# Filler matmuls in the TensorE start-up sequence to keep the array clock warm

A Trainium2 kernel in raw Bass, reviewed for correctness before it was run.

## The reference

~~~python
import numpy as np
import jax
import jax.numpy as jnp
def _softmax(x, axis=-1):
    return jax.nn.softmax(x, axis=axis)
def _gelu(x):
    return jax.nn.gelu(x, approximate=True)
def _silu(x):
    return jax.nn.silu(x)
def _sigmoid(x):
    return jax.nn.sigmoid(x)
def _layernorm(x, axis=-1, eps=1e-5):
    m = jnp.mean(x, axis=axis, keepdims=True)
    v = jnp.var(x, axis=axis, keepdims=True)
    return (x - m) / jnp.sqrt(v + eps)
def _scatter_add(tgt, idx, src, axis=0):
    return tgt.at[idx].add(src)
def _segment_sum(src, seg, n):
    return jax.ops.segment_sum(src, seg, n)
kernel_name = 'mk_adj_preln_d2_adj_512_219ef6'
def setup_inputs(seed: int = 0):
    np.random.seed(seed)
    _w = jnp.asarray
    def _rec_inputs():
        import jax
        import jax.numpy as jnp
        _gk = jax.random.key(seed)
        x = 7.22e-05 + 1 * jax.random.normal(jax.random.fold_in(_gk, 1), (128, 128, 512), jnp.float32)
        _w = (1.0 + jnp.arange(128, dtype=jnp.float32)) ** -0.5
        _w = _w / _w.mean()
        _pij = jnp.clip(0.0625 * _w[:, None] * _w[None, :], 0.0, 1.0)
        _a = jax.random.uniform(jax.random.fold_in(_gk, 2), (128, 128, 128)) < _pij
        _a = jnp.logical_or(_a, jnp.swapaxes(_a, -1, -2))
        _a = jnp.logical_or(_a, jnp.eye(128, dtype=bool))
        _af = _a.astype(jnp.float32)
        _af = _af * jax.random.uniform(jax.random.fold_in(_gk, 3), (128, 128, 128), jnp.float32, 0.05, 1)
        adj = _af
        return x, adj
    x, adj = _rec_inputs()
    def _L0_gnn_setup():
        import jax, jax.numpy as jnp
        import numpy as np
        B, N, F_IN, F_OUT = (8, 2048, 512, 512)
        key = jax.random.key(seed)
        k1, k2, k3, k4 = jax.random.split(key, 4)
        X = jax.random.normal(k1, (B, N, F_IN), dtype=jnp.float32)
        A = jax.random.uniform(k2, (B, N, N), dtype=jnp.float32)
        bound = 1.0 / np.sqrt(F_IN)
        W = jax.random.uniform(k3, (F_IN, F_OUT), dtype=jnp.float32, minval=-bound, maxval=bound)
        b = jax.random.uniform(k4, (F_OUT,), dtype=jnp.float32, minval=-bound, maxval=bound)
        return {'X': X, 'A': A, 'W': W, 'b': b}
    _L0_gnn_all = _L0_gnn_setup()
    _L0_gnn_in = {k: v for k, v in _L0_gnn_all.items() if k in ('W', 'b', )}
    del _L0_gnn_all
    def _L1_gnn_setup():
        import jax, jax.numpy as jnp
        import numpy as np
        EPS_LN = 1e-05
        def hypergraph_conv(x, adj, W, b):
            N, C, _ = adj.shape
            H = (adj != 0).astype(x.dtype)
            w = adj.reshape(N, -1)[:, :C]
            xw = jnp.einsum('ncd,hd->nch', x, W)
            Dn = jnp.einsum('nce,ne->nc', H, w)
            Dn = jnp.where(Dn > 0, 1.0 / Dn, 0.0)
            Be = H.sum(axis=1)
            Be = jnp.where(Be > 0, 1.0 / Be, 0.0)
            m = Be[:, :, None] * jnp.einsum('nce,nch->neh', H, xw)
            out = Dn[:, :, None] * jnp.einsum('nce,neh->nch', H, m)
            return out + b
        def layer_norm(x, g, b):
            mu = jnp.mean(x, axis=-1, keepdims=True)
            var = jnp.var(x, axis=-1, keepdims=True)
            return (x - mu) * jax.lax.rsqrt(var + EPS_LN) * g + b
        key = jax.random.key(seed)
        ks = jax.random.split(key, 4)
        N, C, Din, Dh, Dout = (16, 1024, 512, 1024, 512)
        x = jax.random.normal(ks[0], (N, C, Din), dtype=jnp.float32)
        adj = jax.random.uniform(ks[1], (N, C, C), dtype=jnp.float32, minval=0.1, maxval=1.0)
        W1 = jax.random.normal(ks[2], (Dh, Din), dtype=jnp.float32) * (1.0 / np.sqrt(Din))
        b1 = jnp.zeros((Dh,), dtype=jnp.float32)
        gamma = jnp.ones((Dh,), dtype=jnp.float32)
        beta = jnp.zeros((Dh,), dtype=jnp.float32)
        W2 = jax.random.normal(ks[3], (Dout, Dh), dtype=jnp.float32) * (1.0 / np.sqrt(Dh))
        b2 = jnp.zeros((Dout,), dtype=jnp.float32)
        return {'x': x, 'adj': adj, 'W1': W1, 'b1': b1, 'gamma': gamma, 'beta': beta, 'W2': W2, 'b2': b2}
    _L1_gnn_all = _L1_gnn_setup()
    _L1_gnn_in = {k: v for k, v in _L1_gnn_all.items() if k in ('W1', 'b1', 'gamma', 'beta', 'W2', 'b2', )}
    del _L1_gnn_all
    return {
        "x": x,
        "adj": adj,
        "L0_gnn_W": _L0_gnn_in["W"],
        "L0_gnn_b": _L0_gnn_in["b"],
        "L1_gnn_W1": _L1_gnn_in["W1"],
        "L1_gnn_b1": _L1_gnn_in["b1"],
        "L1_gnn_gamma": _L1_gnn_in["gamma"],
        "L1_gnn_beta": _L1_gnn_in["beta"],
        "L1_gnn_W2": _L1_gnn_in["W2"],
        "L1_gnn_b2": _L1_gnn_in["b2"],
    }
def reference(x, adj, L0_gnn_W, L0_gnn_b, L1_gnn_W1, L1_gnn_b1, L1_gnn_gamma, L1_gnn_beta, L1_gnn_W2, L1_gnn_b2):
    import jax
    import jax.numpy as jnp
    def _L0_gnn_ref(X, A, W, b):
        import jax, jax.numpy as jnp
        import numpy as np
        B, N, F_IN, F_OUT = (8, 2048, 512, 512)
        A_hat = A + jnp.eye(A.shape[-1], dtype=A.dtype)
        d_inv_sqrt = A_hat.sum(axis=-1) ** (-0.5)
        L = A_hat * d_inv_sqrt[:, :, None] * d_inv_sqrt[:, None, :]
        x = X @ W + b
        return jnp.einsum('bij,bjf->bif', L, x)
    def _L1_gnn_ref(x, adj, W1, b1, gamma, beta, W2, b2):
        import jax, jax.numpy as jnp
        import numpy as np
        EPS_LN = 1e-05
        def hypergraph_conv(x, adj, W, b):
            N, C, _ = adj.shape
            H = (adj != 0).astype(x.dtype)
            w = adj.reshape(N, -1)[:, :C]
            xw = jnp.einsum('ncd,hd->nch', x, W)
            Dn = jnp.einsum('nce,ne->nc', H, w)
            Dn = jnp.where(Dn > 0, 1.0 / Dn, 0.0)
            Be = H.sum(axis=1)
            Be = jnp.where(Be > 0, 1.0 / Be, 0.0)
            m = Be[:, :, None] * jnp.einsum('nce,nch->neh', H, xw)
            out = Dn[:, :, None] * jnp.einsum('nce,neh->nch', H, m)
            return out + b
        def layer_norm(x, g, b):
            mu = jnp.mean(x, axis=-1, keepdims=True)
            var = jnp.var(x, axis=-1, keepdims=True)
            return (x - mu) * jax.lax.rsqrt(var + EPS_LN) * g + b
        h = jax.nn.relu(hypergraph_conv(x, adj, W1, b1))
        h = layer_norm(h, gamma, beta)
        y = hypergraph_conv(h, adj, W2, b2)
        return y + x
    h = jnp.maximum(_layernorm(x, axis=-1), 0.0)
    x = x + _L0_gnn_ref(h, adj, L0_gnn_W, L0_gnn_b)
    h = jnp.maximum(_layernorm(x, axis=-1), 0.0)
    x = x + _L1_gnn_ref(h, adj, L1_gnn_W1, L1_gnn_b1, L1_gnn_gamma, L1_gnn_beta, L1_gnn_W2, L1_gnn_b2)
    return x
_drawn_inputs = setup_inputs
def setup_inputs(seed=0):
    import zlib
    import numpy as np
    out = dict(_drawn_inputs(seed))
    spreads = {'L1_gnn_b1': (0.0, 0.1),
     'L1_gnn_gamma': (1.0, 0.2),
     'L1_gnn_beta': (0.0, 0.1),
     'L1_gnn_b2': (0.0, 0.322)}
    factors = {}
    for name, (base, spread) in spreads.items():
        noise = np.random.default_rng([zlib.crc32(name.encode()), seed]).standard_normal(out[name].shape)
        drawn = base * np.exp(spread * noise) if base else spread * noise
        out[name] = jnp.asarray(drawn.astype(out[name].dtype))
    for name, factor in factors.items():
        out[name] = (out[name] * factor).astype(out[name].dtype)
    return out
~~~

## The kernel before

This version passed the check below.

Parts that the change does not touch are left out, as marked.

~~~python
import concourse.bass as bass
from concourse import mybir
from contextlib import ExitStack
def kernel_body(
    nc: bass.Bass,
    x: bass.AP,
    adj: bass.AP,
    W: bass.AP,
    b: bass.AP,
    W1T: bass.AP,
    b1: bass.AP,
    gamma: bass.AP,
    beta: bass.AP,
    W2T: bass.AP,
    b2: bass.AP,
    out: bass.AP,
):
    F32, F16, BF16, I32 = mybir.dt.float32, mybir.dt.float16, mybir.dt.bfloat16, mybir.dt.int32
    ALU = mybir.AluOpType
    ACT = mybir.ActivationFunctionType
    AX = mybir.AxisListType
    NG, N, DIN = x.shape
    DH = W1T.shape[1]
    CH = 512
    KI, KH = DIN // 128, DH // 128
    NP = NG // 2
    HK = KI // 2
    STEADY_FROM, STEADY_TO = 4, NP - 16
    EARLY = 4
    QW = HK * 128
    EPS = 1e-5
    TINY = 1.1754944e-38
    A_SCALE = 2.0 ** 8
    G_SCALE = 2.0 ** 11
    X_SCALE = 2.0 ** 11
    P_SCALE = 2.0 ** 8
    H_SCALE = 2.0 ** 10
    WR_SCALE = 2.0 ** 11
    T1_SCALE = 2.0 ** 2
    Y_EVAC = 2.0 ** -14
    T1_EVAC = T1_SCALE / (P_SCALE * X_SCALE)
    U_EVAC = 2.0 ** -14
    W_TOP = 2.0 ** 14
    C_UNDO = (1.0 / (A_SCALE * G_SCALE ** 2 * Y_EVAC), WR_SCALE / T1_SCALE, WR_SCALE / (P_SCALE * H_SCALE * U_EVAC))
# ... lines 45 to 47 left out
    with ctx:
        def sb(name, shape, dt=F32):
            return ctx.enter_context(nc.sbuf_tensor(name, shape, dt))
        def sem(name):
            return ctx.enter_context(nc.semaphore(name))
        raw_w0, raw_w1 = sb("raw_w0", [128, KI, DIN]), sb("raw_w1", [128, KI, DH])
        raw_t1, raw_w2 = sb("raw_t1", [128, 4, HK, CH]), sb("raw_w2", [128, KH, DIN])
        w0h, w0l = sb("w0h", [128, KI, DIN], F16), sb("w0l", [128, KI, DIN], F16)
        w1h, w1l = sb("w1h", [128, 7, HK, CH], F16), sb("w1l", [128, 7, HK, CH], F16)
        w2h, w2l = sb("w2h", [128, KH, DIN], F16), sb("w2l", [128, KH, DIN], F16)
        gam, bet = sb("gam", [128, KH]), sb("bet", [128, KH])
        bet_wide = sb("bet_wide", [128, KH, 128])
# ... lines 60 to 66 left out
        ident, ident_a = sb("ident", [128, 128]), sb("ident_a", [128, 128])
        ones_wide = sb("ones_wide", [128, 128])
        neg_half, eps_t = sb("neg_half", [128, 4]), sb("eps_t", [128, 2])
        adj_t = sb("adj_t", [128, 3, 2, N])
        rs, cnt = sb("rs", [128, 2, 2]), sb("cnt", [128, 2, 2])
        ahat = sb("ahat", [128, 2, N])
        A_H = sb("A_H", [128, 2, 2, 3, N], F16)
        A_HT = sb("A_HT", [128, 3, 2, 3, N], F16)
        WT = sb("WT", [128, 2, NG], F16)
        cm, inv_t = sb("cm", [128, 2, 2]), sb("inv_t", [128, 2, 2])
        HB = sb("HB", [128, 2, 2, 2, N + 2], F16)
        P_hi, P_lo = sb("P_hi", [128, 4, 2, N], F16), sb("P_lo", [128, 4, 2, N], F16)
        q, qdn = sb("q", [128, 2, 2]), sb("qdn", [128, 2, 2])
        dm, ri = sb("dm", [128, 2]), sb("ri", [128, 2])
# ... lines 81 to 85 left out
        h0 = sb("h0", [128, 2, DIN])
        h0_hi, h0_lo = sb("h0_hi", [128, 2, DIN], F16), sb("h0_lo", [128, 2, DIN], F16)
        h0T_hi, h0T_lo = sb("h0T_hi", [128, 2, DIN], F16), sb("h0T_lo", [128, 2, DIN], F16)
        x1 = sb("x1", [128, 4, DIN])
        raw1, st1 = sb("raw1", [128, 2, 6]), sb("st1", [128, 2, 2, 2])
        u1, sc1, nm1 = sb("u1", [128, 2]), sb("sc1", [128, 2, 2]), sb("nm1", [128, 2, 2])
        xh = sb("xh", [128, 2, DIN])
        xh_hi, xh_lo = sb("xh_hi", [128, 2, DIN], F16), sb("xh_lo", [128, 2, DIN], F16)
        tS = sb("tS", [128, 8, QW])
        th, tl = sb("th", [128, 7, QW], F16), sb("tl", [128, 7, QW], F16)
        hsum, nmu, ssq = sb("hsum", [128, 2, 2]), sb("nmu", [128, 2, 2]), sb("ssq", [128, 2, 2])
        u2, sc2, nm2 = sb("u2", [128, 2]), sb("sc2", [128, 2, 2]), sb("nm2", [128, 2, 2])
        base = sb("base", [128, 6, DIN])
        y = raw_w0[:, 0:2, :]
        yh = raw_w0[:, 2, :].bitcast(F16).rearrange("p (g f) -> p g f", g=2)
        yl = raw_w0[:, 3, :].bitcast(F16).rearrange("p (g f) -> p g f", g=2)
        zh = raw_w1
        hnT_hi = raw_t1[:, 0:2, :, :].rearrange("p t k f -> p (t k f)").bitcast(F16).rearrange("p (g f) -> p g f", g=4)
        hnT_lo = raw_t1[:, 2:4, :, :].rearrange("p t k f -> p (t k f)").bitcast(F16).rearrange("p (g f) -> p g f", g=4)
        out_t = raw_w2[:, 0:2, :]
        uh = raw_w2[:, 2, :].bitcast(F16).rearrange("p (g f) -> p g f", g=2)
        ul = raw_w2[:, 3, :].bitcast(F16).rearrange("p (g f) -> p g f", g=2)
        hn_hi = bet_wide[:, 0:4, :].rearrange("p k r -> p (k r)").bitcast(F16)
        hn_lo = bet_wide[:, 4:8, :].rearrange("p k r -> p (k r)").bitcast(F16)
        vq = raw_w2[:, 4:6, :]
        sq_scrap = raw_w2[:, 6:8, :].rearrange("p k f -> p (k f)")
        x1b = b_all
        HB_hi, HB_lo = HB[:, 0, :, :, :], HB[:, 1, :, :, :]
        w_rows = base[:, 5, 0:N]
        w_halves = base[:, 5, N:2 * N].bitcast(F16).rearrange("p (h c) -> p h c", h=2)
        gram = tS[:, 0:2, 0:N + 1]
        def bank(name):
            return ctx.enter_context(nc.psum_tensor(name, [128, CH], F32))
        ps_e, ps_u, ps_x, ps_y, ps_z = bank("ps_e"), bank("ps_u"), bank("ps_x"), bank("ps_y"), bank("ps_z")
        ps_t, ps_y2, ps_p = bank("ps_t"), bank("ps_y2"), bank("ps_p")
        ps_pp = ps_p[:, :].rearrange("p (g c) -> p g c", g=2)
        GR = (ps_x[:, 0:N], ps_z[:, 0:N])
        SS = (ps_y2[:, 0:N + 1], ps_y2[:, N + 1:2 * N + 1], ps_u[:, 0:KH])
        s_const = sem("consts_built")
        s_bsc = sem("b_scaled")
        s_small, s_b, s_rows = sem("gamma_beta_loaded"), sem("b_loaded"), sem("b1_b2_loaded")
# ... lines 127 to 131 left out
        IN_PSUM, SUMMED, MAGNITUDE, UNROUNDED = 1, 2, 3, 4
# ... lines 133 to 183 left out
        def u_bank(g):
            return ps_e if g > NG - 4 and (NG - g) % 2 else ps_u
        def done(eng, s, n):
            if n > 0:
# ... lines 188 to 303 left out
            do_st(NG - 29); do_ldA(NP - 3); do_ldX(NG - 16); do_tr0h(NG - 18); do_tr0h(NG - 17); do_tr0l(NG - 18)
            do_tr0l(NG - 17); do_trh(NG - 26); do_st(NG - 28); do_trl(NG - 26); do_trA(NP - 7); do_ldX(NG - 15)
            do_trh(NG - 25); do_trl(NG - 25); do_st(NG - 27); do_ldA(NP - 2); do_ldX(NG - 14); do_tr0h(NG - 16)
            do_tr0h(NG - 15); do_tr0l(NG - 16); do_tr0l(NG - 15); do_trh(NG - 24); do_st(NG - 26); do_trl(NG - 24)
            do_trA(NP - 6); do_ldX(NG - 13); do_trh(NG - 23); do_trl(NG - 23); do_st(NG - 25); do_ldX(NG - 12)
            do_ldA(NP - 1); do_tr0h(NG - 14); do_tr0h(NG - 13); do_tr0l(NG - 14); do_tr0l(NG - 13); do_st(NG - 24)
            do_trh(NG - 22); do_trA(NP - 5); do_ldX(NG - 11); do_trl(NG - 22); do_st(NG - 23); do_trh(NG - 21)
            do_ldX(NG - 10); do_trl(NG - 21); do_tr0h(NG - 12); do_tr0h(NG - 11); do_tr0l(NG - 12); do_tr0l(NG - 11)
            do_trA(NP - 4); do_ldX(NG - 9); do_trh(NG - 20); do_trl(NG - 20); do_tr0h(NG - 10); do_st(NG - 22)
            do_ldX(NG - 8); do_trh(NG - 19); do_tr0h(NG - 9); do_tr0l(NG - 10); do_st(NG - 21); do_ldX(NG - 7)
            do_trl(NG - 19); do_tr0l(NG - 9); do_trA(NP - 3); do_tr0h(NG - 8); do_tr0l(NG - 8); do_st(NG - 20)
            do_ldX(NG - 6); do_trh(NG - 18); do_trl(NG - 18); do_tr0h(NG - 7); do_tr0l(NG - 7); do_trh(NG - 17)
            do_st(NG - 19); do_ldX(NG - 5); do_trl(NG - 17); do_tr0h(NG - 6); do_tr0l(NG - 6); do_trh(NG - 16)
            do_trl(NG - 16); do_trA(NP - 2); do_st(NG - 18); do_ldX(NG - 4); do_trh(NG - 15); do_tr0h(NG - 5)
            do_tr0l(NG - 5); do_st(NG - 17); do_ldX(NG - 3); do_trl(NG - 15); do_tr0h(NG - 4); do_tr0l(NG - 4)
            do_trh(NG - 14); do_trl(NG - 14); do_st(NG - 16); do_st(NG - 15); do_trh(NG - 13); do_ldX(NG - 2)
            do_trl(NG - 13); do_tr0h(NG - 3); do_tr0l(NG - 3); do_trA(NP - 1); do_st(NG - 14); do_trh(NG - 12)
            do_ldX(NG - 1); do_trl(NG - 12); do_st(NG - 13); do_trh(NG - 11); do_trl(NG - 11); do_tr0h(NG - 2)
            do_tr0l(NG - 2); do_trh(NG - 10); do_st(NG - 12); do_trl(NG - 10); do_trh(NG - 9); do_tr0h(NG - 1)
            do_trl(NG - 9); do_st(NG - 11); do_tr0l(NG - 1); do_trh(NG - 8); do_trl(NG - 8); do_st(NG - 10)
            do_trh(NG - 7); do_st(NG - 9); do_trl(NG - 7); do_st(NG - 8); do_trh(NG - 6); do_trl(NG - 6)
            do_trh(NG - 5); do_st(NG - 7); do_trl(NG - 5); do_st(NG - 6); do_trh(NG - 4); do_trl(NG - 4)
            do_trh(NG - 3); do_trl(NG - 3); do_st(NG - 5); do_trh(NG - 2); do_trl(NG - 2); do_st(NG - 4)
            do_st(NG - 3); do_trh(NG - 1); do_trl(NG - 1); do_st(NG - 2); do_st(NG - 1)
            for g in (NG - 2, NG - 1):
                landed(sp, s_st, g)
        @block.tensor
        def _(pe):
            def aggregate(ps, lhs_hi, lhs_lo, rhs_hi, rhs_lo):
                for j in range(KI):
                    f = slice(j * 128, (j + 1) * 128)
                    pe.matmul(ps[:, f], lhs_hi[:, f], rhs_hi, start=True, stop=False)
                    pe.matmul(ps[:, f], lhs_hi[:, f], rhs_lo, start=False, stop=False)
                    mm = pe.matmul(ps[:, f], lhs_lo[:, f], rhs_hi, start=False, stop=True)
                return mm
            def with_weights(ps, t_hi, t_lo, w_hi_, w_lo_, blocks, first=None, low=None):
                for n, (t, w) in enumerate(((t_hi, w_hi_), (t_hi, w_lo_), (t_lo, w_hi_))):
                    if low is not None and n == 2:
                        landed(pe, *low)
                    for j in range(blocks):
                        if first is not None and n < 2:
                            pe.wait_ge(first[n], j + 1)
                        mm = pe.matmul(ps, t[:, j * 128:(j + 1) * 128], w[:, j, :],
                                       start=(n == 0 and j == 0), stop=(n == 2 and j == blocks - 1))
                return mm
            def quarter(ps, p, t_at, w_at, begins):
                if p == 0:
                    pe.wait_ge(s_wh[1], w_at + 1)
                    pe.wait_ge(s_wl[1], w_at + 1)
                for n, (t, w) in enumerate(((th, w1h), (th, w1l), (tl, w1h))):
                    for j in range(HK):
                        mm = pe.matmul(ps[:, :], t[:, t_at - 1, j * 128:(j + 1) * 128], w[:, w_at, j, :],
                                       start=(begins and n == 0 and j == 0), stop=(n == 2 and j == HK - 1),
                                       skip_group_check=True)
                return mm
            def gram_of_weight(n, raw, blocks):
                for j in blocks:
                    block_landed(pe, n, j)
                    upper = raw[:, j, :].bitcast(BF16).rearrange("p (c two) -> p c two", two=2)[:, :, 1]
                    last = raw.shape[2] // 128 - 1
                    for c in range(last + 1):
                        cols = slice(c * 128, (c + 1) * 128)
                        mm = pe.matmul(GR[n], upper[:, cols], upper[:, cols], start=(j == 0 and c == 0),
                                       stop=(j == KI - 1 and c == last))
                    if j == KI - 1:
                        mm.then_inc(s_gram[n], 1)
            def weight_sum(n, part):
                if n == 2:
                    pe.wait_ge(s_wsq, KH)
                else:
                    pe.wait_ge(s_diag[n], 1)
                if n == 0:
                    pe.wait_ge(s_bsq, 1)
                if n == 1:
                    pe.wait_ge(s_wst[0], SUMMED)
                pe.wait_ge(s_const, 3)
                pe.matmul(SS[n], ones_wide[:, :], part, start=True, stop=True).then_inc(s_wst[n], 1)
            def beta_row(blocks):
                pe.wait_ge(s_betw, 1)
                pe.wait_ge(s_wst[0], SUMMED)
                pe.wait_ge(s_wst[1], SUMMED)
                for j in blocks:
                    block_landed(pe, 2, j)
                    mm = pe.matmul(ps_y2[:, :], bet_wide[:, j, :], raw_w2[:, j, :], start=(j == 0), stop=(j == KH - 1))
                if blocks[-1] == KH - 1:
                    mm.then_inc(s_vps, 1)
            def spread(ps, lhs_hi, lhs_lo, rhs_hi, rhs_lo):
                pe.matmul(ps, lhs_hi, rhs_hi, start=True, stop=False)
                pe.matmul(ps, lhs_hi, rhs_lo, start=False, stop=False)
                return pe.matmul(ps, lhs_lo, rhs_hi, start=False, stop=True)
            def do_P(p):
                landed(pe, s_tra, p)
                pe.wait_ge(s_hbl, 2 * p + 2)
                pe.wait_ge(s_wr, p + 1)
                done(pe, s_pl, p)
                done(pe, s_dn, p)
                for j in (0, 1):
                    H_T = A_HT[:, p % 3, j, 2, :]
                    pe.matmul(ps_pp[:, j, 0:N + 1], H_T, HB_hi[:, p % 2, j, 0:N + 1], start=True, stop=False)
                    mm = pe.matmul(ps_pp[:, j, 0:N + 1], H_T, HB_lo[:, p % 2, j, 0:N + 1], start=False, stop=True)
                mm.then_inc(s_p, 1)
            def do_Y0(g):
                landed(pe, s_tr0h, g)
                done(pe, s_x1, g - 1 if g < EARLY + 1 else g)
                with_weights(y_bank(g)[:, :], h0T_hi[:, g % 2, :], h0T_lo[:, g % 2, :], w0h, w0l, KI,
                             first=(s_wh[0], s_wl[0]) if g == 0 else None, low=(s_tr0l, g)).then_inc(s_y0, 1)
            def do_Z0(g):
                p, j = g // 2, g % 2
                landed(pe, s_tra, p)
                pe.wait_ge(s_yh, g + 1)
                pe.wait_ge(s_yl, g + 1)
                spread(y_bank(g)[:, :], A_HT[:, p % 3, j, 0, :], A_HT[:, p % 3, j, 1, :], yh[:, j, :], yl[:, j, :])\
                    .then_inc(s_ay, 1)
            def do_T1(g):
                p, j = g // 2, g % 2
                pe.wait_ge(s_xhh, p + 1)
                pe.wait_ge(s_xhl, p + 1)
                pe.wait_ge(s_pl, p + 1)
                done(pe, s_tf, g)
                aggregate(ps_t, xh_hi[:, j, :], xh_lo[:, j, :], P_hi[:, p % 4, j, :], P_lo[:, p % 4, j, :]).then_inc(s_t1, 1)
            def do_M1(p):
                pe.wait_ge(s_tha, p + 1)
                pe.wait_ge(s_tla, p + 1)
                done(pe, s_z4, p)
                quarter(ps_x, p, A11, B11, True).then_inc(s_m1, 1)
            def do_M5(p):
                pe.wait_ge(s_ths, p + 1)
                pe.wait_ge(s_tls, p + 1)
                done(pe, s_z3, p)
                quarter(ps_z, p, S1, T1W, True).then_inc(s_m5, 1)
            def do_M2(p):
                pe.wait_ge(s_tla, p + 1)
                done(pe, s_z2, p)
                if p == 0:
                    pe.wait_ge(s_x1, EARLY)
                quarter(ps_y, p, A12, B21, True).then_inc(s_m2, 1)
            def do_M6(p):
                pe.wait_ge(s_tls, p + 1)
                pe.wait_ge(s_z1, p + 1)
                quarter(ps_x, p, S2, T2W, False).then_inc(s_m6, 1)
            def do_M3(p):
                pe.wait_ge(s_z5, p + 1)
                quarter(ps_z, p, S4, B22, False).then_inc(s_m3, 1)
            def do_M7(p):
                pe.wait_ge(s_z6, p + 1)
                quarter(ps_x, p, S3, T3W, False).then_inc(s_m7, 1)
            def do_M4(p):
                pe.wait_ge(s_z7, p + 1)
                quarter(ps_x, p, A22, T4W, False).then_inc(s_m4, 1)
            def do_U(g):
                landed(pe, s_trh, g)
                done(pe, s_ul, g - 1 if g > NG - 4 else g)
                if g == NG - 3:
                    pe.wait_ge(s_x1, NG)
                if g == 0:
                    pe.wait_ge(s_wst[2], SUMMED)
                with_weights(u_bank(g)[:, :], hnT_hi[:, g % 4, :], hnT_lo[:, g % 4, :], w2h, w2l, KH,
                             first=(s_wh[2], s_wl[2]) if g == 0 else None, low=(s_trl, g)).then_inc(s_u, 1)
            def do_Y2(g):
                p, j = g // 2, g % 2
                pe.wait_ge(s_ul, g + 1)
                done(pe, s_out, g)
                if g == 0:
                    pe.wait_ge(s_v, 1)
                spread(ps_y2[:, :], P_hi[:, p % 4, j, :], P_lo[:, p % 4, j, :], uh[:, j, :], ul[:, j, :]).then_inc(s_y2, 1)
            gram_of_weight(0, raw_w0, range(0, 4))
            weight_sum(0, gram[:, 0, 0:N + 1])
            do_P(0)
            gram_of_weight(1, raw_w1, range(0, 4))
            do_Y0(0); do_Y0(1)
            weight_sum(1, gram[:, 1, 0:N])
            do_Z0(0); do_P(1); do_Z0(1); do_Y0(2)
            weight_sum(2, wsq[:, 0:KH])
            do_Y0(3); do_Z0(2)
            beta_row(range(0, 2))
            do_T1(0); do_Z0(3)
            beta_row(range(2, 4))
            beta_row(range(4, 6))
            do_P(2); do_T1(1)
            beta_row(range(6, 8))
            do_Y0(4); do_M1(0); do_Z0(4); do_M2(0); do_M5(0); do_Y0(5); do_M6(0); do_M3(0); do_T1(2); do_M7(0)
            do_Z0(5); do_T1(3); do_M4(0); do_Y0(6); do_M1(1); do_P(3); do_M2(1); do_Z0(6); do_M6(1); do_Y0(7)
            do_M5(1); do_M3(1); do_M7(1); do_Z0(7); do_M4(1); do_Y0(8); do_T1(4); do_T1(5); do_Z0(8); do_U(0)
            do_Y0(9); do_M1(2); do_U(1); do_Z0(9); do_M6(2); do_P(4); do_Y2(0); do_T1(6); do_M5(2); do_M7(2)
            do_Y0(10); do_M4(2); do_Y2(1); do_T1(7); do_M2(2); do_Z0(10); do_M3(2); do_Y0(11); do_P(5); do_U(2)
            do_M1(3); do_T1(8); do_Z0(11); do_M2(3); do_U(3); do_M6(3); do_Y2(2); do_M5(3); do_M7(3); do_Y0(12)
            do_Y2(3); do_M4(3); do_M3(3); do_Z0(12); do_T1(9); do_U(4)
            for k in range(STEADY_FROM, STEADY_TO):
                do_M1(k); do_Y0(2 * k + 5); do_U(2 * k - 3); do_M6(k); do_Y2(2 * k - 4); do_P(k+2); do_T1(2 * k + 2)
                do_M7(k); do_Z0(2 * k + 5); do_M5(k); do_Y0(2 * k + 6); do_Y2(2 * k - 3); do_M3(k); do_M4(k)
                do_M2(k); do_T1(2 * k + 3); do_U(2 * k - 2); do_Z0(2 * k + 6)
            do_M1(NP - 16); do_Y0(NG - 27); do_U(NG - 35); do_M6(NP - 16); do_Y2(NG - 36); do_P(NP - 14)
            do_T1(NG - 30); do_M7(NP - 16); do_Z0(NG - 27); do_M5(NP - 16); do_Y0(NG - 26); do_Y2(NG - 35)
            do_M3(NP - 16); do_M4(NP - 16); do_M2(NP - 16); do_T1(NG - 29); do_U(NG - 34); do_Z0(NG - 26)
            do_M1(NP - 15); do_Y0(NG - 25); do_U(NG - 33); do_M6(NP - 15); do_Y2(NG - 34); do_P(NP - 13)
            do_T1(NG - 28); do_M7(NP - 15); do_Z0(NG - 25); do_M5(NP - 15); do_Y0(NG - 24); do_Y2(NG - 33)
            do_M3(NP - 15); do_M4(NP - 15); do_M2(NP - 15); do_T1(NG - 27); do_U(NG - 32); do_Z0(NG - 24)
            do_M1(NP - 14); do_Y0(NG - 23); do_U(NG - 31); do_M6(NP - 14); do_Y2(NG - 32); do_P(NP - 12)
            do_T1(NG - 26); do_M7(NP - 14); do_Z0(NG - 23); do_M5(NP - 14); do_Y0(NG - 22); do_Y2(NG - 31)
            do_M3(NP - 14); do_M4(NP - 14); do_M2(NP - 14); do_T1(NG - 25); do_U(NG - 30); do_Z0(NG - 22)
            do_M1(NP - 13); do_Y0(NG - 21); do_U(NG - 29); do_M6(NP - 13); do_Y2(NG - 30); do_P(NP - 11)
            do_T1(NG - 24); do_M7(NP - 13); do_Z0(NG - 21); do_M5(NP - 13); do_Y0(NG - 20); do_Y2(NG - 29)
            do_M3(NP - 13); do_M4(NP - 13); do_M2(NP - 13); do_T1(NG - 23); do_U(NG - 28); do_Z0(NG - 20)
            do_M1(NP - 12); do_Y0(NG - 19); do_U(NG - 27); do_M6(NP - 12); do_Y2(NG - 28); do_P(NP - 10)
            do_T1(NG - 22); do_M7(NP - 12); do_Z0(NG - 19); do_M5(NP - 12); do_Y0(NG - 18); do_Y2(NG - 27)
            do_M3(NP - 12); do_M4(NP - 12); do_M2(NP - 12); do_T1(NG - 21); do_U(NG - 26); do_Z0(NG - 18)
            do_M1(NP - 11); do_Y0(NG - 17); do_U(NG - 25); do_M6(NP - 11); do_Y2(NG - 26); do_P(NP - 9)
            do_T1(NG - 20); do_M7(NP - 11); do_Z0(NG - 17); do_M5(NP - 11); do_Y0(NG - 16); do_Y2(NG - 25)
            do_M3(NP - 11); do_M4(NP - 11); do_M2(NP - 11); do_T1(NG - 19); do_Z0(NG - 16); do_U(NG - 24)
            do_Y0(NG - 15); do_M1(NP - 10); do_U(NG - 23); do_M6(NP - 10); do_Y2(NG - 24); do_P(NP - 8)
            do_T1(NG - 18); do_M7(NP - 10); do_Z0(NG - 15); do_Y2(NG - 23); do_M5(NP - 10); do_Y0(NG - 14)
            do_M3(NP - 10); do_P(NP - 7); do_M4(NP - 10); do_M2(NP - 10); do_Z0(NG - 14); do_T1(NG - 17)
            do_U(NG - 22); do_Y0(NG - 13); do_M1(NP - 9); do_T1(NG - 16); do_M5(NP - 9); do_M6(NP - 9)
            do_Z0(NG - 13); do_M3(NP - 9); do_Y0(NG - 12); do_U(NG - 21); do_Y2(NG - 22); do_Z0(NG - 12)
            do_M7(NP - 9); do_Y0(NG - 11); do_Y2(NG - 21); do_M4(NP - 9); do_M2(NP - 9); do_Z0(NG - 11)
            do_T1(NG - 15); do_U(NG - 20); do_Y0(NG - 10); do_M1(NP - 8); do_P(NP - 6); do_T1(NG - 14)
            do_U(NG - 19); do_M6(NP - 8); do_Y2(NG - 20); do_Z0(NG - 10); do_M7(NP - 8); do_M5(NP - 8)
            do_Y0(NG - 9); do_Y2(NG - 19); do_M3(NP - 8); do_M4(NP - 8); do_M2(NP - 8); do_Z0(NG - 9)
            do_T1(NG - 13); do_U(NG - 18); do_Y0(NG - 8); do_M1(NP - 7); do_U(NG - 17); do_M6(NP - 7)
            do_Y2(NG - 18); do_P(NP - 5); do_Z0(NG - 8); do_T1(NG - 12); do_M7(NP - 7); do_Y0(NG - 7)
            do_Y2(NG - 17); do_M5(NP - 7); do_M2(NP - 7); do_T1(NG - 11); do_M3(NP - 7); do_Z0(NG - 7)
            do_M4(NP - 7); do_U(NG - 16); do_Y0(NG - 6); do_M1(NP - 6); do_U(NG - 15); do_M6(NP - 6); do_Y2(NG - 16)
            do_T1(NG - 10); do_M7(NP - 6); do_M5(NP - 6); do_Y2(NG - 15); do_Z0(NG - 6); do_M3(NP - 6)
            do_M4(NP - 6); do_Y0(NG - 5); do_M2(NP - 6); do_P(NP - 4); do_T1(NG - 9); do_U(NG - 14); do_T1(NG - 8)
            do_M1(NP - 5); do_U(NG - 13); do_M6(NP - 5); do_Y2(NG - 14); do_P(NP - 3); do_Z0(NG - 5); do_M7(NP - 5)
            do_Y0(NG - 4); do_Y2(NG - 13); do_M5(NP - 5); do_M2(NP - 5); do_T1(NG - 7); do_M3(NP - 5); do_M4(NP - 5)
            do_P(NP - 2); do_U(NG - 12); do_M1(NP - 4); do_M2(NP - 4); do_U(NG - 11); do_M6(NP - 4); do_Y2(NG - 12)
            do_T1(NG - 6); do_Z0(NG - 4); do_M5(NP - 4); do_M7(NP - 4); do_Y0(NG - 3); do_Y2(NG - 11); do_M4(NP - 4)
            do_M3(NP - 4); do_T1(NG - 5); do_U(NG - 10); do_P(NP - 1); do_Z0(NG - 3); do_M1(NP - 3); do_Y0(NG - 2)
            do_U(NG - 9); do_Z0(NG - 2); do_M6(NP - 3); do_Y0(NG - 1); do_M7(NP - 3); do_Y2(NG - 10); do_M5(NP - 3)
            do_Y2(NG - 9); do_T1(NG - 4); do_M3(NP - 3); do_T1(NG - 3); do_Z0(NG - 1); do_M4(NP - 3); do_M2(NP - 3)
            do_U(NG - 8); do_M1(NP - 2); do_M2(NP - 2); do_Y2(NG - 8); do_U(NG - 7); do_M6(NP - 2); do_T1(NG - 2)
            do_M5(NP - 2); do_Y2(NG - 7); do_M7(NP - 2); do_M3(NP - 2); do_M4(NP - 2); do_T1(NG - 1); do_U(NG - 6)
            do_M1(NP - 1); do_M2(NP - 1); do_M5(NP - 1); do_M6(NP - 1); do_Y2(NG - 6); do_U(NG - 5); do_M7(NP - 1)
            do_M3(NP - 1); do_Y2(NG - 5); do_M4(NP - 1); do_U(NG - 4); do_U(NG - 3); do_Y2(NG - 4); do_Y2(NG - 3)
            do_U(NG - 2); do_U(NG - 1); do_Y2(NG - 2); do_Y2(NG - 1)
        @block.scalar
        def _(act):
            def square_sum_gamma(blocks):
                act.wait_ge(s_small, 2 * 16)
                for j in blocks:
                    block_landed(act, 2, j)
                    act.activation(w2h[:, j, :], raw_w2[:, j, :], ACT.Square, scale=gam[:, j:j + 1],
                                   accum_out=wsq[:, j:j + 1]).then_inc(s_wsq, 1)
            def split_hi(n, raw, hi, blocks):
                act.wait_ge(s_gsc if n == 2 else s_wsc[n], 1)
                for j in blocks:
                    act.activation(hi[:, j, :], raw[:, j, :], ACT.Copy,
                                   scale=gsc[:, j:j + 1] if n == 2 else wsc[:, n:n + 1]).then_inc(s_wh[n], 1)
            def split_hi_w1(places):
                act.wait_ge(s_wsc[1], 1)
                for k in places:
                    quarter, sums = w1_quarter(k)
                    done(act, s_wsums, sums)
                    act.activation(w1h[:, k, :, :], quarter, ACT.Copy, scale=wsc[:, 1:2]).then_inc(s_wh[1], 1)
            def square_sum_b():
                act.wait_ge(s_b, 16)
                act.activation(b_sc[:, :], b_all[:, :], ACT.Square, scale=128.0 ** -0.5,
                               accum_out=gram[:, 0, N:N + 1]).then_inc(s_bsq, 1)
            def do_rsum(g):
                p, j = g // 2, g % 2
                landed(act, s_adj, p)
                done(act, s_dds, p - 1)
                landed(act, s_tra, p - 2)
                act.activation(A_H[:, p % 2, j, 1, :], adj_t[:, p % 3, j, :], ACT.Copy, accum_out=rs[:, p % 2, j:j + 1]).then_inc(s_rs, 1)
            def do_A_hi(p):
                act.wait_ge(s_ahat, p + 1)
                landed(act, s_tra, p - 2)
                act.activation(A_H[:, p % 2, :, 0, :], ahat[:, :, :], ACT.Copy).then_inc(s_ah, 1)
            def do_cntH(g):
                p, j = g // 2, g % 2
                landed(act, s_tra, p)
                done(act, s_cm, p - 1)
                done(act, s_p, p - 1)
                act.activation(HB_lo[:, p % 2, j, 0:N], A_HT[:, p % 3, j, 2, :], ACT.Copy, accum_out=cnt[:, p % 2, j:j + 1]).then_inc(s_cnt, 1)
            def do_P_hi(g):
                p, j = g // 2, g % 2
                act.wait_ge(s_p, p + 1)
                done(act, s_y2, g - 7)
                done(act, s_qdn, p - 1)
                act.activation(P_hi[:, p % 4, j, :], ps_pp[:, j, 0:N], ACT.Copy, accum_out=q[:, p % 2, j:j + 1]).then_inc(s_ph, 1)
            def do_vq(g):
                p, j = g // 2, g % 2
                act.wait_ge(s_qdn, p + 1)
                if g == 0:
                    act.wait_ge(s_v, 1)
                    act.wait_ge(s_wl[2], KH)
                done(act, s_base2, g - 1)
                act.activation(vq[:, j, :], v_all[:, :], ACT.Copy, scale=qdn[:, p % 2, j:j + 1]).then_inc(s_vq, 1)
            def do_h0_hi(g):
                p, j = g // 2, g % 2
                act.wait_ge(s_ln0, g + 1)
                done(act, s_h0l, g - 1)
                landed(act, s_tr0h, g - 2)
                act.activation(h0_hi[:, j, :], x_t[:, g % 4, :], ACT.Relu, bias=bias0[:, p % 2, j:j + 1],
                               scale=rd0[:, p % 2, j, 0:1]).then_inc(s_h0h, 1)
            def do_h0(g):
                p, j = g // 2, g % 2
                act.wait_ge(s_ln0, g + 1)
                done(act, s_h0l, g - 1)
                act.activation(h0[:, j, :], x_t[:, g % 4, :], ACT.Relu, bias=bias0[:, p % 2, j:j + 1],
                               scale=rd0[:, p % 2, j, 0:1]).then_inc(s_h0, 1)
            def do_yh(g):
                j = g % 2
                act.wait_ge(s_y, g + 1)
                done(act, s_ay, g - 1)
                act.activation(yh[:, j, :], y[:, j, :], ACT.Copy, scale=Y_EVAC).then_inc(s_yh, 1)
            def do_xh(g):
                p, j = g // 2, g % 2
                act.wait_ge(s_ln1, g + 1)
                done(act, s_scr2, g - 1)
                done(act, s_xhl, p)
                act.activation(xh[:, j, :], x1[:, g % 4, :], ACT.Relu, bias=nm1[:, p % 2, j:j + 1],
                               scale=sc1[:, p % 2, j:j + 1]).then_inc(s_xh, 1)
            def do_xh_hi(p):
                act.wait_ge(s_xh, 2 * p + 2)
                done(act, s_t1, 2 * p)
                act.activation(xh_hi[:, :, :], xh[:, :, :], ACT.Copy, scale=X_SCALE).then_inc(s_xhh, 1)
            def do_tf(g):
                p, j = g // 2, g % 2
                act.wait_ge(s_t1, g + 1)
                done(act, s_tla, p)
                done(act, s_tls, p)
                to = tS[:, A21:A22 + 1:3, :] if j else tS[:, A11:A12 + 1, :]
                act.activation(to, ps_t[:, :].rearrange("p (h c) -> p h c", h=2), ACT.Copy, scale=T1_EVAC).then_inc(s_tf, 1)
            def do_thA(p):
                act.wait_ge(s_tf, 2 * p + 2)
                done(act, s_m2, p)
                done(act, s_m4, p)
                act.activation(th[:, 0:3, :], tS[:, A11:A22 + 1, :], ACT.Copy).then_inc(s_tha, 1)
            def do_thS(p):
                act.wait_ge(s_s4, p + 1)
                act.wait_ge(s_s3, p + 1)
                done(act, s_m3, p)
                done(act, s_m7, p)
                act.activation(th[:, 3:7, :], tS[:, S4:S3 + 1, :], ACT.Copy).then_inc(s_ths, 1)
            def do_h(g):
                p, j = g // 2, g % 2
                act.wait_ge(s_z7 if j else s_z2, p + 1)
                act.wait_ge(s_z4 if j else s_z3, p + 1)
                done(act, s_nmu, p - 1)
                act.activation(zh[:, g % 4, :], zh[:, g % 4, :], ACT.Relu, accum_out=hsum[:, p % 2, j:j + 1]).then_inc(s_h, 1)
            def do_sq(g):
                p, j = g // 2, g % 2
                act.wait_ge(s_nmu, p + 1)
                done(act, s_u2, p - 1)
# ... lines 650 to 812 left out
        def _(dve):
            def gram_diagonal(n):
                dve.wait_ge(s_gram[n], 1)
                dve.wait_ge(s_const, 2)
                dve.tensor_tensor(gram[:, n, 0:N], GR[n], ident[:, :], ALU.mult).then_inc(s_diag[n], 1)
            def weight_magnitude(n):
# ... lines 819 to 936 left out
            def do_z1(p):
# ... lines 938 to 941 left out
                dve.wait_ge(s_m1, p + 1)
                z_part(p, 0, 0, ps_x, b1_all).then_inc(s_z1, 1)
            def do_z5(p):
                done(dve, s_hnl, 2 * p - 2)
# ... lines 946 to 951 left out
            def do_z6(p):
                dve.wait_ge(s_m6, p + 1)
                z_part(p, 0, 1, ps_x, b1_all).then_inc(s_z6, 1)
            def do_z3(p):
                dve.wait_ge(s_m3, p + 1)
                dve.wait_ge(s_z6, p + 1)
                z_part(p, 0, 1, ps_z, None).then_inc(s_z3, 1)
            def do_z7(p):
                dve.wait_ge(s_m7, p + 1)
                dve.wait_ge(s_z5, p + 1)
                z_part(p, 1, 1, ps_x, None).then_inc(s_z7, 1)
            def do_z4(p):
                dve.wait_ge(s_m4, p + 1)
                z_part(p, 1, 0, ps_x, b1_all).then_inc(s_z4, 1)
            def do_hn_lo(g):
                dve.wait_ge(s_hnh, g + 1)
# ... lines 968 to 984 left out
            def do_ahat(p):
# ... lines 986 to 988 left out
                if p == 0:
                    dve.wait_ge(s_const, 3)
                dve.scalar_tensor_tensor(out=ahat[:, :, :], in0=adj_t[:, p % 3, :, :], scalar=A_SCALE,
                                         in1=ident_a[:, :].unsqueeze(1).to_broadcast([128, 2, N]),
# ... lines 993 to 1257 left out
        def _(pool):
            pool.memset(neg_half[:, :], -0.5)
            pool.memset(eps_t[:, :], EPS)
            pool.memset(ones_wide[:, :], 1.0)
            pool.memset(ident[:, :], 0.0).then_inc(s_const, 1)
            pool.wait_ge(s_const, 1)
            pool.affine_select(out=ident[:, :], in_=ident[:, :], compare_op=ALU.not_equal, fill=1.0,
                               base=0, pattern=[[-1, 128]], channel_multiplier=1).then_inc(s_const, 1)
            pool.wait_ge(s_const, 2)
            pool.tensor_scalar(ident_a[:, :], ident[:, :], A_SCALE, 0.0, ALU.mult, ALU.add).then_inc(s_const, 1)
            pool.wait_ge(s_const, 3)
            def weight_power(n):
                pool.wait_ge(s_wst[n], MAGNITUDE)
# ... lines 1271 to 1478 left out
def kernel(**inputs):
# ... lines 1480 to 1497 left out
    for name, value in order:
        a = _np.ascontiguousarray(value)
        arrays[f"in_{name}_dram"] = a
        args.append(nc.dram_tensor(f"in_{name}_dram", a.shape, _mybir.dt.from_np(a.dtype), kind="ExternalInput").ap())
    shape = arrays["in_x_dram"].shape
    args.append(nc.dram_tensor("out_0_dram", shape, _mybir.dt.from_np(_np.dtype("float32")), kind="ExternalOutput").ap())
# ... lines 1504 to 1507 left out
~~~

## The change

During the weight preparation and the first graph pairs, TensorE spends long stretches waiting on DMA and on other engines, so its clock gate falls back to half rate. The change adds a helper, `keep_busy`, that issues short fp16 matmuls on an already built constant, with results that nobody reads, into PSUM banks that are idle at that point. They sit in front of the known start-up waits, so that the real matmuls that follow run at full clock. The arithmetic of the kernel is meant to stay the same.

~~~diff
--- before.py
+++ after.py
@@ -465,24 +465,40 @@
                 done(pe, s_out, g)
                 if g == 0:
                     pe.wait_ge(s_v, 1)
                 spread(ps_y2[:, :], P_hi[:, p % 4, j, :], P_lo[:, p % 4, j, :], uh[:, j, :], ul[:, j, :]).then_inc(s_y2, 1)
+            def keep_busy(count, ps):
+                any_halves = ones_wide[:, :].bitcast(F16)
+                for _ in range(count):
+                    pe.matmul(ps[:, 0:256], any_halves[:, 0:128], any_halves[:, :], start=True, stop=True)
+            pe.wait_ge(s_const, 3)
+            keep_busy(14, ps_u)
             gram_of_weight(0, raw_w0, range(0, 4))
+            keep_busy(18, ps_u)
             weight_sum(0, gram[:, 0, 0:N + 1])
+            keep_busy(60, ps_x)
             do_P(0)
             gram_of_weight(1, raw_w1, range(0, 4))
             do_Y0(0); do_Y0(1)
             weight_sum(1, gram[:, 1, 0:N])
-            do_Z0(0); do_P(1); do_Z0(1); do_Y0(2)
+            keep_busy(10, ps_x)
+            do_Z0(0); do_P(1)
+            keep_busy(8, ps_x)
+            do_Z0(1); do_Y0(2)
             weight_sum(2, wsq[:, 0:KH])
-            do_Y0(3); do_Z0(2)
+            do_Y0(3)
+            keep_busy(14, ps_x)
+            do_Z0(2)
             beta_row(range(0, 2))
+            keep_busy(6, ps_x)
             do_T1(0); do_Z0(3)
             beta_row(range(2, 4))
             beta_row(range(4, 6))
             do_P(2); do_T1(1)
             beta_row(range(6, 8))
-            do_Y0(4); do_M1(0); do_Z0(4); do_M2(0); do_M5(0); do_Y0(5); do_M6(0); do_M3(0); do_T1(2); do_M7(0)
+            do_Y0(4)
+            keep_busy(48, ps_x)
+            do_M1(0); do_Z0(4); do_M2(0); do_M5(0); do_Y0(5); do_M6(0); do_M3(0); do_T1(2); do_M7(0)
             do_Z0(5); do_T1(3); do_M4(0); do_Y0(6); do_M1(1); do_P(3); do_M2(1); do_Z0(6); do_M6(1); do_Y0(7)
             do_M5(1); do_M3(1); do_M7(1); do_Z0(7); do_M4(1); do_Y0(8); do_T1(4); do_T1(5); do_Z0(8); do_U(0)
             do_Y0(9); do_M1(2); do_U(1); do_Z0(9); do_M6(2); do_P(4); do_Y2(0); do_T1(6); do_M5(2); do_M7(2)
             do_Y0(10); do_M4(2); do_Y2(1); do_T1(7); do_M2(2); do_Z0(10); do_M3(2); do_Y0(11); do_P(5); do_U(2)
~~~

## The check

The check is the build for the chip, then a run in the instruction-level simulator with its race detector on. The run must end, and the outputs must be finite and agree with the reference within bounds. The ways it can end:

A. it passes
B. a data race: two accesses to the same memory (SBUF, PSUM or DRAM) that nothing orders, a PSUM bank conflict among them
C. a semaphore race: a wait that different increments can meet, or an increment or clear that is not ordered with a wait and can change what the wait sees
D. deadlock or hang: instructions wait on each other for ever, whether the build finds the cycle, the simulator stops, or the run times out
E. NaN or inf turns up in an output or on the way
F. wrong values: finite, but they differ from the reference by more than the check allows
G. a read of memory that was never written or still holds another tile's data, or an access out of bounds
H. the build refuses the kernel: no space, an operand or instruction that the hardware rules do not allow, or a check of the builder such as low-precision accumulation
I. the chip stops the program with an error

## The review, before the run

The change touches only the TensorE program. It adds 178 matmuls (14+18+60+10+8+14+6+48), one wait, and no semaphore increments. The possible faults are a clobbered PSUM bank, a race on the source operand, a broken accumulation group, or an operand the builder refuses.

**ps_x, the riskiest bank.** `GR[0]` is `ps_x[:, 0:N]`. It is filled by `gram_of_weight(0, ...)` and read by VectorE in `gram_diagonal(0)`, which increments `s_diag[0]`. The filler between those two steps, `keep_busy(18, ps_u)`, goes to another bank.

The first filler into ps_x, `keep_busy(60, ps_x)`, follows `weight_sum(0, ...)`, which has already executed `pe.wait_ge(s_diag[n], 1)`. The VectorE read is therefore complete before the overwrite, and no bank collision is possible.

All later ps_x fillers (10, 8, 14, 6, 48) come before `do_M1(0)`. Nothing reads ps_x until `do_z1(0)`, which waits on `s_m1`.

**Could ps_x be a Y0/Z0 bank?** `y_bank` is not shown. `do_Y0` waits for `s_x1 >= g-1` while g < 5, which fits exactly two alternating banks. `do_M2(0)`, which writes ps_y, waits for `s_x1 >= EARLY`. `u_bank` shares ps_e at the tail behind `s_x1 >= NG`. So the banks are ps_e and ps_y.

**ps_u.** The fillers (14 and 18) run before `weight_sum(0)`. The first meaningful writer is `weight_sum(2, ...)` into `ps_u[:, 0:KH]` with `start=True`, later in the same in-order engine. Its reader waits on `s_wst[2]`. `do_U(0)` comes after `s_wst[2] >= SUMMED`. No filler targets ps_u after that sum.

**Accumulation groups.** Each filler has `start=True, stop=True`, so it opens and closes its own group. By the Trainium skill's PSUM page, a first matmul clears the written-bits of its whole bank, so an open group in the same bank would lose its partial sum. The groups open around fillers are the `beta_row` chunks, in ps_y2. The ps_z group of `gram_of_weight(1)` is closed within its call, and no filler uses ps_z.

`do_M1(0)` starts with `start=True` over all 512 columns. The 256 filler columns are overwritten before M6, M7 and M4 accumulate.

**ones_wide.** It is written once by `pool.memset(ones_wide[:, :], 1.0)`, ahead of the `s_const` increments. The new `pe.wait_ge(s_const, 3)` is the same wait `weight_sum` already uses for this tensor. It has its own allocation, and none of the visible aliases cover it. A reuse in omitted code that is ordered only behind the last `weight_sum` would be a race, because the readers now extend to the 48 fillers after `do_Y0(4)`; nothing shown suggests one.

**Deadlock.** The three increments of `s_const` come from GpSimd's first instructions, which do not wait on TensorE. The fillers have no waits of their own, so the order of the existing waits is unchanged.

**Shapes and dtypes.** The bitcast gives `[128, 256]` fp16. The stationary operand is 128×128, the moving operand is 128×256, and the output is `[128, 256]` fp32, which is 1 KiB inside one 2 KiB bank. Bitcasts followed by slicing already occur in this kernel.

**Numerics.** fp32 1.0 is 0x3F800000, so its halves are 0x0000 (0.0) and 0x3F80 (1.875 in fp16). The largest sum is 128 × 1.875² = 450, which is finite. These values are never read.

**Least trusted place.** `keep_busy(60, ps_x)` reuses the Gram bank, and its safety rests on the `s_diag[0]` wait inside the preceding `weight_sum(0)`. That wait is present for n = 0.

Chances: A 94%, B 3%, C 0.5%, D 0.5%, E 0.3%, F 0.7%, G 0.3%, H 0.6%, I 0.1%.

Forecast: A.

## The result

The version passed the check. It also gave the right result on a Trainium2 chip.

## Which parts matter

Each of these was run through the same check:

- the change without its part at lines 475 to 479 (from `do_Z0(0); do_P(1); do_Z0(1); do_Y0(2)`) of the kernel before: passed the check
- the change without its part at lines 484 to 484 (from `do_Y0(4); do_M1(0); do_Z0(4); do_M2(0); do_M5(0); do_Y0(5); do_M6(0); `) of the kernel before: passed the check

## Why

The kernel stays correct because every filler result lands in a bank whose old content is already consumed and whose next real use starts afresh.

**ps_x after the first Gram sum.** `GR` maps the first Gram matrix to `ps_x[:, 0:N]`. VectorE reads it in `dve.tensor_tensor(gram[:, n, 0:N], GR[n], ident[:, :], ALU.mult).then_inc(s_diag[n], 1)`. In TensorE's program, `weight_sum(0, ...)` executes `pe.wait_ge(s_diag[n], 1)` before `keep_busy(60, ps_x)` is issued, so the read is over before the bank is overwritten. The filler placed before that wait is `keep_busy(18, ps_u)`. Had it named ps_x, columns 0 to 255 would have been overwritten while VectorE could still be reading columns 0 to 127 (not run).

**ps_u.** Its two fillers, 14 and 18 matmuls, come before `weight_sum(2, ...)`, which writes `ps_u[:, 0:KH]` with `start=True`. The same engine issues both, so their writes land in that order. The later `do_U(0)` waits for `s_wst[2]` to reach `SUMMED` and also starts its own group. A ps_u filler after `weight_sum(2, ...)` could destroy the sum before it is read (not run).

**The handover to M1.** After the 48 fillers, `quarter(ps_x, p, A11, B11, True)` starts a group over all 512 columns, so nothing of the filler remains. `do_z1` waits on `s_m1`. A ps_x filler between `do_M1(0)` and `do_M6(0)` would have broken this, because M6 passes `False` and adds to what M1 left (not run).

**The open group.** `beta_row` opens a group in ps_y2 at block 0 and closes it at the last block, over several calls. `keep_busy(6, ps_x)` stands inside that span. As the Trainium skill's PSUM page states, a starting matmul clears the written-bits of its whole bank in the quadrants it writes, so a ps_y2 filler there would have lost the partial sum (not run). ps_x is a different bank.

**The Y0 and Z0 banks.** `keep_busy(14, ps_x)` comes after `do_Y0(2)` and `do_Y0(3)`. If `y_bank` returned ps_x for either, a result still in use could be lost. `y_bank` is left out above. The `s_x1` waits point to ps_e and ps_y, and the passing run supports this.

**The source operand.** `ones_wide` is written by GpSimd's memset, and the new `pe.wait_ge(s_const, 3)` covers it before the first filler. Without that wait the first fillers could read the tensor before it is written (not run). GpSimd reaches the count of 3 without waiting on TensorE, so the earlier wait closes no cycle. The halves of fp32 1.0 are 0 and 1.875 in fp16, so the largest product sum is 128 × 1.875² = 450, which is finite.

**The runs with a part left out.** Dropping the 10, 8, 14 and 6 fillers passed, and dropping the 48 passed. Neither group is needed for correctness or makes up for another one. No run removed the 14, 18 and 60 fillers alone; the version before the change, which has no fillers, also passed.

The evidence does not settle whether the clock stayed at full rate or whether the kernel became faster. It also does not show which individual wait is strictly necessary.

## On a chip

The check's race detector counts a PSUM bank conflict as a race, and the version passed it. The chip run stated above gave the right result, which agrees with the waits in the code. A simulator pass leaves open whether the fillers really hold the clock up: the Trainium skill's TensorE page describes an activity-driven clock gate, but no timing is shown.

## The review in hindsight

The forecast was right. The deciding step was on the riskiest bank: "The first filler into ps_x, `keep_busy(60, ps_x)`, follows `weight_sum(0, ...)`, which has already executed `pe.wait_ge(s_diag[n], 1)`." It ties the overwrite to the completed VectorE read and notes that the filler before that wait uses ps_u.

The review handled the omitted `y_bank` well. It inferred the banks from the `s_x1` waits. It also found the one group left open across fillers, `beta_row` in ps_y2, and checked that `do_M1(0)` starts over the full bank. The possible reuse of `ones_wide` in omitted code was marked as open, and the race detector reported no such race.

## What to carry to other kernels

When matmuls with unread results are added, check for each one that the last real reader of its bank has been waited for earlier in the same engine's program, and that the next real writer starts a new group over every column that will be read. Check also that no accumulation group is open in that bank, because a starting matmul clears the written-bits of the whole bank in the quadrants it writes. The source operand needs a wait on its writer ahead of the first added read, and must not be rewritten before the last added read.
